# Reordering the per-engine schedules so that normalisation statistics, halo rows and filter steps start earlier in the wave loop

A Trainium2 kernel in raw Bass, reviewed for correctness before it was run.

## The reference

~~~python
import numpy as np
import jax
import jax.numpy as jnp
def _softmax(x, axis=-1):
    return jax.nn.softmax(x, axis=axis)
def _gelu(x):
    return jax.nn.gelu(x, approximate=True)
def _silu(x):
    return jax.nn.silu(x)
def _sigmoid(x):
    return jax.nn.sigmoid(x)
def _layernorm(x, axis=-1, eps=1e-05):
    m = jnp.mean(x, axis=axis, keepdims=True)
    v = jnp.var(x, axis=axis, keepdims=True)
    return (x - m) / jnp.sqrt(v + eps)
def _scatter_add(tgt, idx, src, axis=0):
    return tgt.at[idx].add(src)
def _segment_sum(src, seg, n):
    return jax.ops.segment_sum(src, seg, n)
kernel_name = 'mk_conv_preact_d2_conv_nchw256_r4_9e6244'
def setup_inputs(seed: int=0):
    np.random.seed(seed)
    _w = jnp.asarray
    def _rec_inputs():
        import jax
        import jax.numpy as jnp
        _gk = jax.random.key(seed)
        x = -0.000125 + 0.9999 * jax.random.normal(jax.random.fold_in(_gk, 1), (2, 64, 64, 64), jnp.float32)
        return x
    x = _rec_inputs()
    def _L0_conv_setup():
        import jax, jax.numpy as jnp
        import numpy as np
        B, N, D = (2, 64, 64)
        key = jax.random.key(seed)
        ks = jax.random.split(key, 9)
        s = 1.0 / np.sqrt(D)
        return {'pair_repr': jax.random.normal(ks[0], (B, N, N, D), dtype=jnp.float32), 'Wa': jax.random.uniform(ks[1], (D, D), jnp.float32, -s, s), 'ba': jax.random.uniform(ks[2], (D,), jnp.float32, -s, s), 'Wb': jax.random.uniform(ks[3], (D, D), jnp.float32, -s, s), 'bb': jax.random.uniform(ks[4], (D,), jnp.float32, -s, s), 'Wg': jax.random.uniform(ks[5], (D, D), jnp.float32, -s, s), 'bg': jax.random.uniform(ks[6], (D,), jnp.float32, -s, s), 'Wo': jax.random.uniform(ks[7], (D, D), jnp.float32, -s, s), 'bo': jax.random.uniform(ks[8], (D,), jnp.float32, -s, s)}
    _L0_conv_all = _L0_conv_setup()
    _L0_conv_in = {k: v for k, v in _L0_conv_all.items() if k in ('Wa', 'ba', 'Wb', 'bb', 'Wg', 'bg', 'Wo', 'bo')}
    del _L0_conv_all
    def _L1_conv_setup():
        import jax, jax.numpy as jnp
        import numpy as np
        from jax import lax
        B, C, H, W = (8, 64, 32, 32)
        KS = 4
        key = jax.random.key(seed)
        x = jax.random.normal(key, (B, C, H, W), dtype=jnp.float32)
        k1 = jnp.array([1.0, 3.0, 3.0, 1.0], dtype=jnp.float32)
        k2 = jnp.outer(k1, k1)
        k2 = k2 / k2.sum() * 4.0
        filt = jnp.broadcast_to(k2[None, None, :, :], (C, 1, KS, KS)).astype(jnp.float32)
        return {'x': x, 'filt': filt}
    _L1_conv_all = _L1_conv_setup()
    _L1_conv_in = {k: v for k, v in _L1_conv_all.items() if k in ('filt',)}
    del _L1_conv_all
    return {'x': x, 'L0_conv_Wa': _L0_conv_in['Wa'], 'L0_conv_ba': _L0_conv_in['ba'], 'L0_conv_Wb': _L0_conv_in['Wb'], 'L0_conv_bb': _L0_conv_in['bb'], 'L0_conv_Wg': _L0_conv_in['Wg'], 'L0_conv_bg': _L0_conv_in['bg'], 'L0_conv_Wo': _L0_conv_in['Wo'], 'L0_conv_bo': _L0_conv_in['bo'], 'L1_conv_filt': _L1_conv_in['filt']}
def reference(x, L0_conv_Wa, L0_conv_ba, L0_conv_Wb, L0_conv_bb, L0_conv_Wg, L0_conv_bg, L0_conv_Wo, L0_conv_bo, L1_conv_filt):
    import jax
    import jax.numpy as jnp
    def _L0_conv_ref(pair_repr, Wa, ba, Wb, bb, Wg, bg, Wo, bo):
        import jax, jax.numpy as jnp
        import numpy as np
        B, N, D = (2, 64, 64)
        a = pair_repr @ Wa + ba
        b = pair_repr @ Wb + bb
        g = jax.nn.sigmoid(pair_repr @ Wg + bg)
        ab = jnp.einsum('bijk,bikl->bijl', a, b)
        return g * ab @ Wo + bo
    def _L1_conv_ref(x, filt):
        import jax, jax.numpy as jnp
        import numpy as np
        from jax import lax
        B, C, H, W = (8, 64, 32, 32)
        KS = 4
        k = filt.shape[-1]
        c = x.shape[1]
        pad = k - 2
        p0 = (pad + 1) // 2
        p1 = pad // 2
        return lax.conv_general_dilated(x, filt, window_strides=(2, 2), padding=((p0, p1 + 1), (p0, p1 + 1)), lhs_dilation=(2, 2), dimension_numbers=('NCHW', 'OIHW', 'NCHW'), feature_group_count=c)
    def _gn(v, G=32, eps=1e-05):
        B_, C_, H_, W_ = v.shape
        g = v.reshape(B_, G, C_ // G, H_, W_)
        m = jnp.mean(g, axis=(2, 3, 4), keepdims=True)
        s = jnp.var(g, axis=(2, 3, 4), keepdims=True)
        return ((g - m) / jnp.sqrt(s + eps)).reshape(v.shape)
    def _ln_c(v, eps=1e-06):
        m = jnp.mean(v, axis=1, keepdims=True)
        s = jnp.var(v, axis=1, keepdims=True)
        return (v - m) / jnp.sqrt(s + eps)
    def _ln_t(v, eps=1e-05):
        m = jnp.mean(v, axis=-1, keepdims=True)
        s = jnp.var(v, axis=-1, keepdims=True)
        return (v - m) / jnp.sqrt(s + eps)
    def _to_tokens(v):
        B_, C_, H_, W_ = v.shape
        return v.reshape(B_, C_, H_ * W_).transpose(0, 2, 1)
    def _from_tokens(t, like):
        B_, C_, H_, W_ = like.shape
        return t.transpose(0, 2, 1).reshape(B_, C_, H_, W_)
    x = x + _L0_conv_ref(_gn(x), L0_conv_Wa, L0_conv_ba, L0_conv_Wb, L0_conv_bb, L0_conv_Wg, L0_conv_bg, L0_conv_Wo, L0_conv_bo)
    x = x + _L1_conv_ref(_gn(x), L1_conv_filt)
    return x
_drawn_inputs = setup_inputs
def setup_inputs(seed=0):
    import zlib
    import numpy as np
    out = dict(_drawn_inputs(seed))
    spreads = {}
    factors = {}
    for name, (base, spread) in spreads.items():
        noise = np.random.default_rng([zlib.crc32(name.encode()), seed]).standard_normal(out[name].shape)
        drawn = base * np.exp(spread * noise) if base else spread * noise
        out[name] = jnp.asarray(drawn.astype(out[name].dtype))
    for name, factor in factors.items():
        out[name] = (out[name] * factor).astype(out[name].dtype)
    return out
~~~

## The kernel before

This version passed the check below.

~~~python
import numpy as np
import concourse.bass as bass
from concourse import mybir
from contextlib import ExitStack
WAVES = 4
ROWS = 8
CH = 4
TAPS = 16
def place():
    p = np.arange(128)
    return p // 8, p % 8
def mask_columns():
    p = np.arange(128)
    c, q = place()
    average = (c[:, None] // 2 == c[None, :] // 2) / 16.0
    above = (p[:, None] == p[None, :] + 1) & (q[None, :] != 7)
    bottom = average * (q == 7)[None, :]
    return [m.astype(np.float32) for m in (average, np.eye(128), above, bottom)]
def parameter_columns(Wa, ba, Wb, bb, Wg, bg, Wo, bo, filt):
    order = (8 * np.arange(8)[None, :] + np.arange(8)[:, None]).reshape(64)
    wa = np.concatenate([Wa[:, order]] * 2, axis=0)
    wg, wb, wo = (np.concatenate([m] * 2, axis=0) for m in (Wg, Wb, Wo))
    cols = np.tile(np.stack([ba[order], bg], axis=1), (2, 1))
    rows = np.tile(np.concatenate([bb, bo])[None, :], (128, 1))
    channel = 16 * np.arange(WAVES)[None, :] + place()[0][:, None]
    taps = filt.reshape(64, TAPS)[channel].reshape(128, WAVES * TAPS)
    return [wa, wg, wb, wo, cols, rows, taps]
def preact_pair_mix_blur(nc, x, params, out):
    fp32 = mybir.dt.float32
    ALU = mybir.AluOpType
    ACT = mybir.ActivationFunctionType
    B, C, H, D = x.shape
    UNITS = 2 * WAVES
    LAST = WAVES - 1
    EPS = 1e-5
    def slab_view(image, w, b):
        return image[b, 16 * w:16 * w + 16, :, :].rearrange("c (q r) d -> (c q) (r d)", r=ROWS)
    ctx = ExitStack()
    with ctx:
        def sb(name, shape):
            return ctx.enter_context(nc.sbuf_tensor(name, shape, fp32))
        def pb(name, shape):
            return ctx.enter_context(nc.psum_tensor(name, shape, fp32))
        def sem(name):
            return ctx.enter_context(nc.semaphore(name))
        par = sb("par", [128, params.shape[1]])
        ends = np.cumsum([0, 128, 128, 128, 128, 64, 64, 64, 64, 2, 2 * D, WAVES * TAPS]).tolist()
        average, ident, above, bottom, W_A, W_G, W_B, W_O, bcol, brow, ftap = (
            par[:, a:b] for a, b in zip(ends, ends[1:]))
        MASKS = ends[2]
        bb = brow[:, 0:D].rearrange("p (b n d) -> p b n d", b=1, n=1)
        bo = brow[:, D:2 * D].rearrange("p (n d) -> p n d", n=1)
        ftap = ftap.rearrange("p (w a b) -> p w a b", w=WAVES, a=4)
        xs = sb("xs", [128, WAVES, 2, ROWS, D])
        gn = sb("gn", [128, WAVES, ROWS, 2, D])
        xb = sb("xb", [128, WAVES, 2, ROWS, D])
        rt = sb("rt", [128, WAVES, ROWS * 128])
        at = sb("at", [128, 2, 2, CH, D])
        bsb = sb("bsb", [128, 2, 2, CH, D])
        gate = sb("gate", [128, 2, 2, 256])
        zt = sb("zt", [128, WAVES, ROWS * 128])
        x1 = sb("x1", [128, WAVES, 2, ROWS + 1, D + 1])
        x1b = sb("x1b", [128, ROWS, D])
        y = sb("y", [128, WAVES, 2, ROWS, D])
        prod = sb("prod", [128, 2, 2, ROWS, D])
        part = sb("part", [128, 2, WAVES, 2, 6])
        mv = sb("mv", [128, 2, WAVES, 2, 2])
        minus = sb("minus", [128, 2, 2, WAVES, 2])
        nmu = minus[:, :, 0, :, :]
        dev = sb("dev", [128, 2, WAVES, 2])
        square = sb("square", [128, 2, WAVES, 2])
        veps = sb("veps", [128, 2, WAVES, 2])
        rstd = sb("rstd", [128, 2, WAVES, 2])
        coef = sb("coef", [128, WAVES, 2, 5])
        terms = sb("terms", [128, WAVES, 2, 5])
        beta = coef[:, :, :, 4]
        taps = terms[:, :, 0, 0:4]
        tsum = sb("tsum", [128, WAVES])
        diag = sb("diag", [128, 4, 128])
        half = sb("half", [128, 4])
        warm = sb("warm", [128, 1])
        zeros = sb("zeros", [128, 128])
        ps_ag = pb("ps_ag", [128, 2, 512])
        ps_ab = pb("ps_ab", [128, 2, 512])
        ps_ot = pb("ps_ot", [128, 2, 512])
        ps_f = pb("ps_f", [128, 512])
        ps_s = pb("ps_s", [128, 512])
        last_acc = ps_ab[:, 1, :].rearrange("p (r d) -> p r d", d=D)
        MEANS, SQUARES, COPY = 0, 16, 24
        def below(w):
            return (ps_ot[:, 0, 0:2 * D] if w == LAST else ps_f[:, 0:2 * D]).rearrange("p (b d) -> p b d", b=2)
        masks_in, params_in = sem("masks_in"), sem("params_in")
        xs_in = [[sem(f"xs_in{w}_{b}") for b in range(2)] for w in range(WAVES)]
        stored = sem("stored")
        half_set, zeros_set = sem("half_set"), sem("zeros_set")
        dve_step, pool_step = sem("dve_step"), sem("pool_step")
        to_stat, stat_done, veps_ready = sem("to_stat"), sem("stat_done"), sem("veps_ready")
        minus_ready = sem("minus_ready")
        rstd_done, gn0_ready, gn_ready, xb_ready = sem("rstd_done"), sem("gn0_ready"), sem("gn_ready"), sem("xb_ready")
        t_done, rt_ready, rt0_dve = sem("t_done"), sem("rt_ready"), sem("rt0_dve")
        a_done, at_ready = sem("a_done"), sem("at_ready")
        b_done, bsb_ready = sem("b_done"), sem("bsb_ready")
        g_done, gate_ready = sem("g_done"), sem("gate_ready")
        ab_done, zt_ready = sem("ab_done"), sem("zt_ready")
        o_done, x1_ready = sem("o_done"), sem("x1_ready")
        taps_ready, diag_ready, nt_ready = sem("taps_ready"), sem("diag_ready"), sem("nt_ready")
        tsum_ready = sem("tsum_ready")
        pad_ready, halo_done, halo_ready = sem("pad_ready"), sem("halo_done"), sem("halo_ready")
        coef_ready, prod_ready = sem("coef_ready"), sem("prod_ready")
        base0_ready, base1_ready = sem("base0_ready"), sem("base1_ready")
        right_ready = sem("right_ready")
        add_done, y_dve = sem("add_done"), sem("y_dve")
        last_base, last_sum, last_shift = sem("last_base"), sem("last_sum"), sem("last_shift")
        block = ctx.enter_context(nc.Block())
        XJOBS = [range(0, 1), range(1, 2), range(2, 4)]
        X1JOB = len(XJOBS)
        def nth(job, step):
            return 2 * job + step + 1
        def job_of(tile, job):
            k, ws = (0, XJOBS[job]) if job < X1JOB else (1, range(job - X1JOB, job - X1JOB + 1))
            cols = tile[:, k, ws.start:ws.stop]
            return cols.rearrange("p w b -> p (w b)") if len(cols.shape) == 3 else cols.rearrange("p w b s -> p (w b) s")
        def both_of(job):
            k, ws = (0, XJOBS[job]) if job < X1JOB else (1, range(job - X1JOB, job - X1JOB + 1))
            return minus[:, k, :, ws.start:ws.stop, :].rearrange("p s w b -> p s (w b)")
        def columns(job):
            return 2 * len(XJOBS[job]) if job < X1JOB else 2
        def unit_of(wave, n):
            return wave.rearrange("p (r t n x) -> p n t r x", r=ROWS, t=2, n=2)[:, n]
        def by_row(half):
            return half.rearrange("p t (r x) -> p t r x", r=ROWS)
        def rows_of(wave, n):
            return wave.rearrange("p (i r q) -> p i r q", r=ROWS, q=8)[:, :, 4 * n:4 * n + 4, :]
        def by_image(bank):
            return bank.rearrange("p (r i q) -> p i r q", r=4, q=8)
        @block.sync
        def _(sp):
            def load(w, b):
                sp.dma_start(xs[:, w, b, :, :].rearrange("p r d -> p (r d)"),
                             slab_view(x, w, b)).then_inc(xs_in[w][b], 16)
            load(0, 0)
            load(0, 1)
            sp.dma_start(par[:, 0:MASKS], params[:, 0:MASKS]).then_inc(masks_in, 16)
            for b in range(2):
                load(1, b)
            sp.dma_start(par[:, MASKS:], params[:, MASKS:]).then_inc(params_in, 16)
            for w in range(2, WAVES):
                for b in range(2):
                    load(w, b)
            def store(w, b):
                sp.dma_start(slab_view(out, w, b),
                             y[:, w, b, :, :].rearrange("p r d -> p (r d)")).then_inc(stored, 16)
            for w in range(LAST):
                for b in range(2):
                    sp.wait_ge(add_done, 2 * w + b + 1)
                    store(w, b)
            for b in range(2):
                sp.wait_ge(y_dve, b + 1)
                store(LAST, b)
            sp.wait_ge(stored, 16 * 2 * WAVES)
        @block.gpsimd
        def _(pool):
            own_steps = [0]
            def link(ins):
                own_steps[0] += 1
                ins.then_inc(pool_step, 1)
                pool.wait_ge(pool_step, own_steps[0])
            def inverse_root(job):
                pool.wait_ge(veps_ready, job + 1)
                nc.gpsimd.tensor_tensor(job_of(rstd, job), job_of(veps, job), half[:, 0:columns(job)],
                                        ALU.pow).then_inc(rstd_done, 1)
            def filter_coefs(w):
                inverse_root(X1JOB + w)
                pool.wait_ge(rstd_done, X1JOB + w + 1)
                pool.wait_ge(nt_ready, w + 1)
                last = nc.gpsimd.tensor_tensor(
                    coef[:, w, :, :], terms[:, w, :, :],
                    rstd[:, 1, w, :].rearrange("p (b o) -> p b o", o=1).broadcast_to([128, 2, 5]), ALU.mult)
                if w < LAST:
                    link(last)
                    last = nc.gpsimd.tensor_scalar(coef[:, w, :, 0], coef[:, w, :, 0], 1.0, 1.0, ALU.add, ALU.mult)
                last.then_inc(coef_ready, 1)
            def filter_base(w):
                pool.wait_ge(coef_ready, w + 1)
                nc.gpsimd.tensor_scalar(y[:, w, 0, :, :], x1[:, w, 0, 0:ROWS, 0:D], coef[:, w, 0, 0:1], beta[:, w, 0:1],
                                        ALU.mult, ALU.add).then_inc(base0_ready, 1)
            def normalise(w):
                for b in range(2):
                    last = nc.gpsimd.tensor_scalar(gn[:, w, :, b, :], xs[:, w, b, :, :], nmu[:, 0, w, b:b + 1],
                                                   rstd[:, 0, w, b:b + 1], ALU.add, ALU.mult)
                last.then_inc(gn_ready, 1)
            def add_bo(w):
                for b in range(2):
                    pool.wait_ge(xs_in[w][b], 16)
                    nc.gpsimd.tensor_tensor(xb[:, w, b, :, :], xs[:, w, b, :, :],
                                            bo.broadcast_to([128, ROWS, D]), ALU.add).then_inc(xb_ready, 1)
            def add_product(w, b, k):
                n = 2 * w + b
                pool.wait_ge(prod_ready, 2 * n + k + 1)
                return nc.gpsimd.tensor_tensor(y[:, w, b, :, :], y[:, w, b, :, :], prod[:, n % 2, k, :, :], ALU.add)
            def add_products(w, b):
                pool.wait_ge(right_ready, 2 * w + b + 1)
                link(add_product(w, b, 0))
                add_product(w, b, 1).then_inc(add_done, 1)
            nc.gpsimd.memset(half[:], -0.5).then_inc(half_set, 1)
            pool.wait_ge(half_set, 1)
            inverse_root(0)
            pool.wait_ge(params_in, 16)
            pool.wait_ge(gn0_ready, 2)
            add_bo(0)
            inverse_root(1)
            pool.wait_ge(rstd_done, 2)
            normalise(1)
            add_bo(1)
            add_bo(2)
            inverse_root(2)
            pool.wait_ge(rstd_done, 3)
            normalise(2)
            normalise(3)
            add_bo(3)
            pool.wait_ge(taps_ready, 1)
            for k in range(4):
                last = nc.gpsimd.tensor_scalar(diag[:, k, :], ident, taps[:, LAST, k:k + 1], 0.0, ALU.mult, ALU.add)
            last.then_inc(diag_ready, 1)
            filter_coefs(0)
            filter_base(0)
            add_products(0, 0)
            add_products(0, 1)
            filter_coefs(1)
            filter_base(1)
            add_products(1, 0)
            add_products(1, 1)
            filter_coefs(2)
            filter_base(2)
            filter_coefs(LAST)
            add_products(2, 0)
            pool.wait_ge(right_ready, 6)
            add_product(2, 1, 0).then_inc(add_done, 1)
        @block.scalar
        def _(act):
            act.wait_ge(half_set, 1)
            nc.scalar.activation(warm[:], half[:, 0:1], ACT.Sigmoid)
            def transposed_out(w, n):
                act.wait_ge(t_done, 2 * w + n + 1)
                nc.scalar.activation(rows_of(rt[:, w, :], n), by_image(ps_ot[:, n, :]), ACT.Copy).then_inc(rt_ready, 1)
            def a_out(g):
                act.wait_ge(a_done, g + 1)
                if g >= 2:
                    act.wait_ge(ab_done, g - 1)
                nc.scalar.activation(at[:, g % 2, :, :, :].rearrange("p b c j -> p b (c j)"), ps_ag[:, :, 0:256],
                                     ACT.Identity, bias=bcol[:, 0:1]).then_inc(at_ready, 1)
            def gate_out(g):
                act.wait_ge(g_done, g + 1)
                if g >= 2:
                    act.wait_ge(zt_ready, g - 1)
                nc.scalar.activation(gate[:, g % 2, :, :], ps_ag[:, :, 256:512], ACT.Sigmoid, bias=bcol[:, 1:2]).then_inc(gate_ready, 1)
            def halo_row(w):
                act.wait_ge(halo_done, w + 1)
                nc.scalar.activation(x1[:, w, :, ROWS, 0:D], below(w), ACT.Copy).then_inc(halo_ready, 1)
            def mean_column(w):
                act.wait_ge(minus_ready, X1JOB + w + 1)
                act.wait_ge(tsum_ready, 1)
                nc.scalar.activation(x1[:, w, :, :, D],
                                     nmu[:, 1, w, :].rearrange("p (b r) -> p b r", r=1).broadcast_to([128, 2, ROWS + 1]),
                                     ACT.Copy, scale=-1.0).then_inc(pad_ready, 1)
                nc.scalar.activation(terms[:, w, :, 4], nmu[:, 1, w, :], ACT.Copy,
                                     scale=tsum[:, w:w + 1]).then_inc(nt_ready, 1)
            def filter_base1(w):
                act.wait_ge(coef_ready, w + 1)
                if w >= 1:
                    act.wait_ge(right_ready, 2 * w)
                nc.scalar.activation(ps_f[:].rearrange("p (r d) -> p r d", d=D), x1[:, w, 1, 0:ROWS, 0:D], ACT.Identity,
                                     bias=beta[:, w, 1:2], scale=coef[:, w, 1, 0:1]).then_inc(base1_ready, 1)
            def filter_product(w, b, k):
                n = 2 * w + b
                act.wait_ge(coef_ready, w + 1)
                act.wait_ge(halo_ready, w + 1)
                if n >= 2:
                    act.wait_ge(add_done, n - 1)
                nc.scalar.activation(prod[:, n % 2, k, :, :], x1[:, w, b, 1:ROWS + 1, k:D + k], ACT.Copy,
                                     scale=coef[:, w, b, k + 2:k + 3]).then_inc(prod_ready, 1)
            transposed_out(0, 0)
            act.wait_ge(params_in, 16)
            for b in range(2):
                last = nc.scalar.activation(terms[:, :, b, 0:4].rearrange("p w (a b) -> p w a b", b=2),
                                            ftap[:, :, 1:4:2, 1:4:2], ACT.Copy)
            last.then_inc(taps_ready, 1)
            for g in range(UNITS):
                w, n = divmod(g, 2)
                if n == 0:
                    a_out(g)
                    if w >= 2:
                        halo_row(w - 2)
                        mean_column(w - 2)
                    gate_out(g)
                    if w >= 2:
                        filter_product(w - 2, 0, 0)
                else:
                    if 1 <= w < LAST:
                        transposed_out(w + 1, 0)
                    a_out(g)
                    if w >= 2:
                        filter_product(w - 2, 0, 1)
                    if w == 0:
                        transposed_out(w + 1, 0)
                    if w < LAST:
                        transposed_out(w + 1, 1)
                    gate_out(g)
                    if w >= 2:
                        filter_base1(w - 2)
                        filter_product(w - 2, 1, 0)
                        filter_product(w - 2, 1, 1)
            halo_row(LAST - 1)
            mean_column(LAST - 1)
            act.wait_ge(x1_ready, 2 * LAST + 1)
            nc.scalar.activation(last_acc, x1[:, LAST, 0, 0:ROWS, 0:D], ACT.Copy,
                                 scale=taps[:, LAST, 0:1]).then_inc(last_base, 1)
            mean_column(LAST)
            filter_product(LAST - 1, 0, 0)
            halo_row(LAST)
            filter_product(LAST - 1, 0, 1)
            filter_base1(LAST - 1)
            act.wait_ge(nt_ready, WAVES)
            act.wait_ge(halo_ready, WAVES)
            act.wait_ge(add_done, 2 * LAST - 2)
            nc.scalar.activation(prod[:, 1, 1, :, :], x1[:, LAST, 0, 1:ROWS + 1, 0:D], ACT.Identity,
                                 bias=terms[:, LAST, 0, 4:5], scale=taps[:, LAST, 2:3]).then_inc(last_shift, 1)
            filter_product(LAST - 1, 1, 0)
            act.wait_ge(coef_ready, WAVES)
            nc.scalar.activation(x1b[:], x1[:, LAST, 1, 0:ROWS, 0:D], ACT.Identity,
                                 bias=beta[:, LAST, 1:2]).then_inc(last_base, 1)
        @block.vector
        def _(dve):
            steps = [0]
            def link(ins):
                steps[0] += 1
                ins.then_inc(dve_step, 1)
                dve.wait_ge(dve_step, steps[0])
            def x_part(w, b):
                dve.wait_ge(xs_in[w][b], 16)
                return nc.vector.bn_stats(part[:, 0, w, b, :], xs[:, w, b, :, :].rearrange("p r d -> p (r d)"))
            def x1_part(w, b):
                dve.wait_ge(x1_ready, 2 * w + b + 1)
                ins = nc.vector.bn_stats(part[:, 1, w, b, :], x1[:, w, b, 0:ROWS, 0:D])
                if b == 1:
                    link(ins)
            def aggregate(job):
                for n in range(columns(job)):
                    last = nc.vector.bn_aggr(job_of(mv, job)[:, n, :], job_of(part, job)[:, n, :])
                last.then_inc(to_stat, 1)
            def deviation(job):
                n = columns(job)
                mean = ps_s[:, MEANS:MEANS + n]
                dve.wait_ge(stat_done, nth(job, 0))
                nc.vector.tensor_scalar(both_of(job), ps_s[:, MEANS:MEANS + 16].rearrange("p (s n) -> p s n", s=2)[:, :, 0:n],
                                        -1.0, None, ALU.mult).then_inc(minus_ready, 1)
                nc.vector.tensor_tensor(job_of(dev, job), job_of(mv, job)[:, :, 0], mean, ALU.subtract)
                link(nc.vector.tensor_tensor(ps_s[:, COPY:COPY + n], job_of(mv, job)[:, :, 0], mean, ALU.subtract))
                nc.vector.tensor_tensor(job_of(square, job), job_of(dev, job), ps_s[:, COPY:COPY + n],
                                        ALU.mult).then_inc(to_stat, 1)
            def variance(job):
                n = columns(job)
                dve.wait_ge(stat_done, nth(job, 1))
                nc.vector.scalar_tensor_tensor(job_of(veps, job), ps_s[:, SQUARES:SQUARES + n], EPS, both_of(job)[:, 1, :],
                                               ALU.add, ALU.subtract).then_inc(veps_ready, 1)
            def b_out(g):
                dve.wait_ge(b_done, g + 1)
                if g >= 2:
                    dve.wait_ge(ab_done, g - 1)
                nc.vector.tensor_tensor(
                    bsb[:, g % 2, :, :, :],
                    ps_ab[:, :, 256:512].rearrange("p b (c l) -> p b c l", l=D),
                    bb.broadcast_to([128, 2, CH, D]), ALU.add).then_inc(bsb_ready, 1)
            def z_out(g):
                w, n = divmod(g, 2)
                dve.wait_ge(gate_ready, g + 1)
                dve.wait_ge(ab_done, g + 1)
                nc.vector.tensor_tensor(unit_of(zt[:, w, :], n), by_row(ps_ab[:, :, 0:256]), by_row(gate[:, g % 2, :, :]),
                                        ALU.mult).then_inc(zt_ready, 1)
            def x1_out(w, b):
                if b == 0:
                    dve.wait_ge(o_done, w + 1)
                dve.wait_ge(xb_ready, 2 * w + b + 1)
                nc.vector.tensor_tensor(x1[:, w, b, 0:ROWS, 0:D], ps_ot[:, b, :].rearrange("p (r d) -> p r d", d=D),
                                        xb[:, w, b, :, :], ALU.add).then_inc(x1_ready, 1)
            def filter_right(w, b):
                dve.wait_ge((base0_ready, base1_ready)[b], w + 1)
                dve.wait_ge(pad_ready, w + 1)
                base = (y[:, w, 0, :, :], ps_f[:].rearrange("p (r d) -> p r d", d=D))[b]
                nc.vector.scalar_tensor_tensor(y[:, w, b, :, :], x1[:, w, b, 0:ROWS, 1:D + 1], coef[:, w, b, 1:2], base,
                                               ALU.mult, ALU.add).then_inc(right_ready, 1)
            def filter_right_both(w):
                dve.wait_ge(base1_ready, w + 1)
                dve.wait_ge(halo_ready, w + 1)
                acc = ps_f[:].rearrange("p (r d) -> p r d", d=D)
                link(nc.vector.scalar_tensor_tensor(acc, x1[:, w, 1, 0:ROWS, 1:D + 1], coef[:, w, 1, 1:2], acc,
                                                    ALU.mult, ALU.add))
                nc.vector.scalar_tensor_tensor(y[:, w, 1, :, :], x1[:, w, 1, 1:ROWS + 1, 1:D + 1], coef[:, w, 1, 3:4], acc,
                                               ALU.mult, ALU.add).then_inc(right_ready, 1)
            def last_tap(k):
                row, col = k // 2, k % 2
                link(nc.vector.scalar_tensor_tensor(last_acc, x1[:, LAST, 0, row:ROWS + row, col:D + col],
                                                    taps[:, LAST, k:k + 1], last_acc, ALU.mult, ALU.add))
            nc.vector.memset(zeros[:], 0.0).then_inc(zeros_set, 1)
            for b in range(2):
                last = x_part(0, b)
            link(last)
            aggregate(0)
            deviation(0)
            variance(0)
            x_part(1, 0)
            dve.wait_ge(rstd_done, 1)
            dve.wait_ge(minus_ready, 1)
            for n in range(2):
                for b in range(2):
                    last = nc.vector.tensor_scalar(gn[:, 0, 4 * n:4 * n + 4, b, :], xs[:, 0, b, 4 * n:4 * n + 4, :],
                                                   nmu[:, 0, 0, b:b + 1], rstd[:, 0, 0, b:b + 1], ALU.add, ALU.mult)
                last.then_inc(gn0_ready, 1)
            link(x_part(1, 1))
            dve.wait_ge(t_done, 2)
            for n in range(2):
                nc.vector.tensor_copy(rows_of(rt[:, 0, :], 1)[:, 8 * n:8 * n + 8],
                                      by_image(ps_ot[:, 1, :])[:, 8 * n:8 * n + 8]).then_inc(rt0_dve, 1)
            aggregate(1)
            x_part(2, 0)
            for g in range(UNITS):
                w, n = divmod(g, 2)
                if g == 0:
                    deviation(1)
                    b_out(0)
                    variance(1)
                    x_part(2, 1)
                    z_out(0)
                elif g == 1:
                    x_part(3, 0)
                    b_out(1)
                    link(x_part(3, 1))
                    aggregate(2)
                    dve.wait_ge(params_in, 16)
                    nc.vector.tensor_reduce(tsum[:], ftap[:, :, 1:4:2, 1:4:2], mybir.AxisListType.XY,
                                            ALU.add).then_inc(tsum_ready, 1)
                    z_out(1)
                elif n == 0:
                    job = 2 if g == 2 else X1JOB + w - 2
                    deviation(job)
                    variance(job)
                    b_out(g)
                    x1_out(w - 1, 0)
                    x1_out(w - 1, 1)
                    z_out(g)
                    if w >= 2:
                        filter_right(w - 2, 0)
                else:
                    if w == 1:
                        x1_part(w - 1, 0)
                        x1_part(w - 1, 1)
                    b_out(g)
                    if w > 1:
                        x1_part(w - 1, 0)
                    if w == LAST:
                        z_out(g)
                    if w > 1:
                        x1_part(w - 1, 1)
                    aggregate(X1JOB + w - 1)
                    if w < LAST:
                        z_out(g)
                    if w >= 2:
                        filter_right(w - 2, 1)
            job = X1JOB + LAST
            x1_out(LAST, 0)
            deviation(job - 1)
            x1_out(LAST, 1)
            variance(job - 1)
            x1_part(LAST, 0)
            x1_part(LAST, 1)
            aggregate(job)
            deviation(job)
            dve.wait_ge(last_base, 1)
            dve.wait_ge(pad_ready, WAVES)
            last_tap(1)
            variance(job)
            filter_right(LAST - 1, 0)
            dve.wait_ge(halo_ready, WAVES)
            last_tap(3)
            filter_right_both(LAST - 1)
            dve.wait_ge(last_shift, 1)
            link(nc.vector.tensor_tensor(last_acc, last_acc, prod[:, 1, 1, :, :], ALU.add))
            dve.wait_ge(rstd_done, job + 1)
            nc.vector.scalar_tensor_tensor(y[:, LAST, 0, :, :], last_acc, rstd[:, 1, LAST, 0:1], x1[:, LAST, 0, 0:ROWS, 0:D],
                                           ALU.mult, ALU.add).then_inc(y_dve, 1)
            dve.wait_ge(last_base, 2)
            dve.wait_ge(last_sum, 1)
            nc.vector.scalar_tensor_tensor(y[:, LAST, 1, :, :], ps_ag[:, 0, :].rearrange("p (r d) -> p r d", d=D),
                                           rstd[:, 1, LAST, 1:2], x1b[:], ALU.mult, ALU.add).then_inc(y_dve, 1)
        @block.tensor
        def _(pe):
            def idle_products(n, bank=ps_ab[:, 0, :]):
                for _ in range(n):
                    nc.tensor.matmul(bank[:, 0:128], zeros[:], zeros[:], start=True, stop=True)
            def stat_product(job, step):
                n = columns(job)
                pe.wait_ge(to_stat, nth(job, step))
                if step == 0:
                    if job >= 1:
                        pe.wait_ge(veps_ready, job)
                    nc.tensor.matmul(ps_s[:, MEANS:MEANS + 16].rearrange("p (s n) -> p s n", s=2)[:, :, 0:n], average,
                                     job_of(mv, job).rearrange("p n s -> p s n"), start=True,
                                     stop=True).then_inc(stat_done, 1)
                else:
                    pe.wait_ge(minus_ready, job + 1)
                    nc.tensor.matmul(ps_s[:, SQUARES:SQUARES + n], average, job_of(square, job), start=True,
                                     stop=True).then_inc(stat_done, 1)
            def transposes(w, n):
                if w == 0:
                    pe.wait_ge(gn0_ready, n + 1)
                else:
                    pe.wait_ge(gn_ready, w)
                    if w >= 2:
                        pe.wait_ge(x1_ready, 2 * w - 3 + n)
                for r in range(4):
                    last = nc.tensor.matmul(
                        ps_ot[:, n, 128 * r:128 * r + 128].rearrange("p (x t q) -> p t x q", t=2, q=8),
                        gn[:, w, 4 * n + r, :, :].rearrange("p b d -> p (b d)"),
                        ident.rearrange("p (t x q) -> p t x q", t=2, q=8), start=True, stop=True, is_transpose=True)
                last.then_inc(t_done, 1)
            def unit_images(g, b, t):
                w, n = divmod(g, 2)
                return rt[64 * b:64 * b + 64, w, 512 * n:512 * n + 512].rearrange(
                    "p (c t r q) -> p t c r q", c=CH, t=2, q=8)[:, t]
            def product_a(g):
                w = g // 2
                if g < 2:
                    pe.wait_ge(rt0_dve, g + 1)
                pe.wait_ge(rt_ready, 2 * w + 1)
                if g >= 1:
                    pe.wait_ge(gate_ready, g)
                for b in range(2):
                    for t in range(2):
                        last = nc.tensor.matmul(
                            ps_ag[64 * t:64 * t + 64, b, 0:256].rearrange("p (c j) -> p c j", c=CH),
                            W_A[64 * b:64 * b + 64, :],
                            unit_images(g, b, t).rearrange("p c r q -> p c (r q)"), start=True, stop=True)
                last.then_inc(a_done, 1)
            def product_b(g):
                if g >= 1:
                    pe.wait_ge(zt_ready, g)
                for c in range(CH):
                    for b in range(2):
                        for t in range(2):
                            last = nc.tensor.matmul(
                                ps_ab[64 * t:64 * t + 64, b, 256 + 64 * c:320 + 64 * c],
                                unit_images(g, b, t)[:, c].rearrange("p r q -> p (r q)"), W_B[64 * b:64 * b + 64, :],
                                start=True, stop=True)
                last.then_inc(b_done, 1)
            def product_g(g):
                pe.wait_ge(at_ready, g + 1)
                for b in range(2):
                    for t in range(2):
                        m = 64 * (b ^ t)
                        last = nc.tensor.matmul(
                            ps_ag[m:m + 64, t, 256:512].rearrange("p (r c q) -> p c r q", r=ROWS, q=8),
                            W_G[64 * b:64 * b + 64, :], unit_images(g, b, t), start=True, stop=True)
                last.then_inc(g_done, 1)
            def product_ab(g):
                pe.wait_ge(at_ready, g + 1)
                pe.wait_ge(bsb_ready, g + 1)
                for c in range(CH):
                    for b in range(2):
                        for t in range(2):
                            m, k = 64 * (b ^ t), slice(64 * t, 64 * t + 64)
                            last = nc.tensor.matmul(
                                ps_ab[m:m + 64, t, 0:256].rearrange("p (r c q) -> p c r q", r=ROWS, q=8)[:, c],
                                bsb[k, g % 2, b, c, :],
                                at[k, g % 2, b, c, :].rearrange("p (r q) -> p r q", q=8), start=True, stop=True)
                last.then_inc(ab_done, 1)
            def product_o(w):
                pe.wait_ge(zt_ready, 2 * w + 2)
                if w == LAST:
                    pe.wait_ge(x1_ready, 2 * LAST)
                else:
                    pe.wait_ge(rt_ready, 2 * w + 3)
                for r in range(ROWS):
                    for h in range(2):
                        for t in range(2):
                            last = nc.tensor.matmul(
                                ps_ot[64 * t:64 * t + 64, h ^ t, 64 * r:64 * r + 64],
                                zt[64 * h:64 * h + 64, w, 128 * r + 64 * t:128 * r + 64 * t + 64],
                                W_O[64 * h:64 * h + 64, :], start=True, stop=True)
                last.then_inc(o_done, 1)
            def halo(w):
                pe.wait_ge(x1_ready, 2 * w + 2)
                pe.wait_ge(to_stat, nth(X1JOB + w, 0))
                if 1 <= w < LAST:
                    pe.wait_ge(right_ready, 2 * w)
                mean = mv[:, 1, w, :, 0].rearrange("p (b d) -> p b d", d=1).broadcast_to([128, 2, D])
                nc.tensor.matmul(below(w), above, x1[:, w, :, 0, 0:D], start=True, stop=False)
                nc.tensor.matmul(below(w), bottom, mean, start=False, stop=True).then_inc(halo_done, 1)
            def last_product(k):
                row, col = k // 2, k % 2
                return nc.tensor.matmul(ps_ag[:, 0, :].rearrange("p (r d) -> p r d", d=D), diag[:, k, :],
                                        x1[:, LAST, 1, row:ROWS + row, col:D + col], start=(k == 0), stop=(k == 3))
            pe.wait_ge(zeros_set, 1)
            idle_products(10)
            pe.wait_ge(masks_in, 16)
            stat_product(0, 0)
            idle_products(2)
            stat_product(0, 1)
            idle_products(7)
            transposes(0, 0)
            transposes(0, 1)
            idle_products(4)
            pe.wait_ge(params_in, 16)
            for g in range(UNITS):
                w, n = divmod(g, 2)
                if g == 0:
                    product_a(g)
                    stat_product(1, 0)
                    product_b(g)
                    stat_product(1, 1)
                elif n == 0:
                    job = 2 if g == 2 else X1JOB + w - 2
                    product_a(g)
                    stat_product(job, 0)
                    if w >= 2:
                        halo(w - 2)
                    product_b(g)
                    stat_product(job, 1)
                    product_o(w - 1)
                elif g == 1 or w == LAST:
                    product_a(g)
                    product_b(g)
                    if g == 1:
                        transposes(w + 1, 0)
                        transposes(w + 1, 1)
                else:
                    transposes(w + 1, 0)
                    product_a(g)
                    product_b(g)
                    transposes(w + 1, 1)
                product_g(g)
                product_ab(g)
            idle_products(2, ps_ot[:, 0, :])
            product_o(LAST)
            stat_product(X1JOB + LAST - 1, 0)
            halo(LAST - 1)
            stat_product(X1JOB + LAST - 1, 1)
            idle_products(4)
            pe.wait_ge(diag_ready, 1)
            pe.wait_ge(gate_ready, UNITS)
            pe.wait_ge(x1_ready, 2 * WAVES)
            last_product(0)
            stat_product(X1JOB + LAST, 0)
            halo(LAST)
            stat_product(X1JOB + LAST, 1)
            pe.wait_ge(pad_ready, WAVES)
            last_product(1)
            pe.wait_ge(halo_ready, WAVES)
            last_product(2)
            last_product(3).then_inc(last_sum, 1)
def kernel(x, L0_conv_Wa, L0_conv_ba, L0_conv_Wb, L0_conv_bb, L0_conv_Wg, L0_conv_bg, L0_conv_Wo, L0_conv_bo,
           L1_conv_filt):
    import concourse.bacc as _bacc
    from concourse.bass_utils import run_bass_kernel_spmd as _run
    given = [np.asarray(a) for a in (L0_conv_Wa, L0_conv_ba, L0_conv_Wb, L0_conv_bb, L0_conv_Wg, L0_conv_bg,
                                     L0_conv_Wo, L0_conv_bo, L1_conv_filt)]
    arrays = {
        "x": np.ascontiguousarray(x),
        "params": np.ascontiguousarray(np.concatenate(mask_columns() + parameter_columns(*given), axis=1)),
    }
    nc = _bacc.Bacc("TRN2", target_bir_lowering=False, num_devices=1)
    args = [nc.dram_tensor(n, a.shape, mybir.dt.from_np(a.dtype), kind="ExternalInput").ap()
            for n, a in arrays.items()]
    out = nc.dram_tensor("out", arrays["x"].shape, mybir.dt.float32, kind="ExternalOutput").ap()
    preact_pair_mix_blur(nc, *args, out)
    return _run(nc, [arrays], core_ids=[0]).results[0]["out"]
~~~

## The change

The change keeps the arithmetic and moves work earlier in each engine's instruction stream. Statistics for the last two input waves and for the first two residual waves are multiplied on the tensor engine and turned into variances up to about one unit sooner. The mean column, halo row, second-image filter base and filter products then fill the gaps around the gate activations. On GpSimd, the coefficients of the next wave are computed between the product additions of the previous one, so the vector engine waits less for its filter bases.

~~~diff
--- before.py
+++ after.py
@@ -211,30 +211,32 @@
             inverse_root(1)
             pool.wait_ge(rstd_done, 2)
             normalise(1)
             add_bo(1)
-            add_bo(2)
             inverse_root(2)
             pool.wait_ge(rstd_done, 3)
             normalise(2)
             normalise(3)
+            add_bo(2)
             add_bo(3)
             pool.wait_ge(taps_ready, 1)
             for k in range(4):
                 last = nc.gpsimd.tensor_scalar(diag[:, k, :], ident, taps[:, LAST, k:k + 1], 0.0, ALU.mult, ALU.add)
             last.then_inc(diag_ready, 1)
             filter_coefs(0)
             filter_base(0)
             add_products(0, 0)
-            add_products(0, 1)
             filter_coefs(1)
             filter_base(1)
+            add_products(0, 1)
             add_products(1, 0)
-            add_products(1, 1)
+            pool.wait_ge(right_ready, 4)
+            link(add_product(1, 1, 0))
             filter_coefs(2)
             filter_base(2)
+            add_product(1, 1, 1).then_inc(add_done, 1)
+            add_products(2, 0)
             filter_coefs(LAST)
-            add_products(2, 0)
             pool.wait_ge(right_ready, 6)
             add_product(2, 1, 0).then_inc(add_done, 1)
         @block.scalar
         def _(act):
@@ -289,38 +291,38 @@
                 w, n = divmod(g, 2)
                 if n == 0:
                     a_out(g)
                     if w >= 2:
+                        mean_column(w - 2)
                         halo_row(w - 2)
-                        mean_column(w - 2)
+                        filter_base1(w - 2)
+                        filter_product(w - 2, 0, 0)
                     gate_out(g)
                     if w >= 2:
-                        filter_product(w - 2, 0, 0)
+                        filter_product(w - 2, 0, 1)
                 else:
                     if 1 <= w < LAST:
                         transposed_out(w + 1, 0)
                     a_out(g)
                     if w >= 2:
-                        filter_product(w - 2, 0, 1)
+                        filter_product(w - 2, 1, 0)
                     if w == 0:
                         transposed_out(w + 1, 0)
                     if w < LAST:
                         transposed_out(w + 1, 1)
                     gate_out(g)
                     if w >= 2:
-                        filter_base1(w - 2)
-                        filter_product(w - 2, 1, 0)
                         filter_product(w - 2, 1, 1)
+            mean_column(LAST - 1)
             halo_row(LAST - 1)
-            mean_column(LAST - 1)
             act.wait_ge(x1_ready, 2 * LAST + 1)
             nc.scalar.activation(last_acc, x1[:, LAST, 0, 0:ROWS, 0:D], ACT.Copy,
                                  scale=taps[:, LAST, 0:1]).then_inc(last_base, 1)
+            filter_product(LAST - 1, 0, 0)
             mean_column(LAST)
-            filter_product(LAST - 1, 0, 0)
-            halo_row(LAST)
             filter_product(LAST - 1, 0, 1)
             filter_base1(LAST - 1)
+            halo_row(LAST)
             act.wait_ge(nt_ready, WAVES)
             act.wait_ge(halo_ready, WAVES)
             act.wait_ge(add_done, 2 * LAST - 2)
             nc.scalar.activation(prod[:, 1, 1, :, :], x1[:, LAST, 0, 1:ROWS + 1, 0:D], ACT.Identity,
@@ -435,52 +437,53 @@
                     x_part(3, 0)
                     b_out(1)
                     link(x_part(3, 1))
                     aggregate(2)
+                    deviation(2)
+                    z_out(1)
+                    variance(2)
                     dve.wait_ge(params_in, 16)
                     nc.vector.tensor_reduce(tsum[:], ftap[:, :, 1:4:2, 1:4:2], mybir.AxisListType.XY,
                                             ALU.add).then_inc(tsum_ready, 1)
-                    z_out(1)
                 elif n == 0:
-                    job = 2 if g == 2 else X1JOB + w - 2
-                    deviation(job)
-                    variance(job)
                     b_out(g)
+                    if w >= 2:
+                        filter_right(w - 2, 0)
                     x1_out(w - 1, 0)
                     x1_out(w - 1, 1)
                     z_out(g)
-                    if w >= 2:
-                        filter_right(w - 2, 0)
+                    x1_part(w - 1, 0)
+                    if w == 1:
+                        x1_part(w - 1, 1)
+                        aggregate(X1JOB)
                 else:
-                    if w == 1:
-                        x1_part(w - 1, 0)
-                        x1_part(w - 1, 1)
                     b_out(g)
                     if w > 1:
-                        x1_part(w - 1, 0)
+                        x1_part(w - 1, 1)
+                        aggregate(X1JOB + w - 1)
+                    if w < LAST:
+                        deviation(X1JOB + w - 1)
+                    z_out(g)
                     if w == LAST:
-                        z_out(g)
-                    if w > 1:
-                        x1_part(w - 1, 1)
-                    aggregate(X1JOB + w - 1)
-                    if w < LAST:
-                        z_out(g)
-                    if w >= 2:
+                        filter_right(w - 2, 1)
+                        deviation(X1JOB + w - 1)
+                    else:
+                        variance(X1JOB + w - 1)
+                    if w == 2:
                         filter_right(w - 2, 1)
             job = X1JOB + LAST
             x1_out(LAST, 0)
-            deviation(job - 1)
             x1_out(LAST, 1)
             variance(job - 1)
             x1_part(LAST, 0)
             x1_part(LAST, 1)
             aggregate(job)
+            filter_right(LAST - 1, 0)
             deviation(job)
             dve.wait_ge(last_base, 1)
             dve.wait_ge(pad_ready, WAVES)
             last_tap(1)
             variance(job)
-            filter_right(LAST - 1, 0)
             dve.wait_ge(halo_ready, WAVES)
             last_tap(3)
             filter_right_both(LAST - 1)
             dve.wait_ge(last_shift, 1)
@@ -617,15 +620,16 @@
                     stat_product(1, 0)
                     product_b(g)
                     stat_product(1, 1)
                 elif n == 0:
-                    job = 2 if g == 2 else X1JOB + w - 2
                     product_a(g)
-                    stat_product(job, 0)
-                    if w >= 2:
-                        halo(w - 2)
+                    if w == 2:
+                        halo(0)
+                    elif w == LAST:
+                        stat_product(X1JOB + 1, 1)
                     product_b(g)
-                    stat_product(job, 1)
+                    if w == LAST:
+                        halo(1)
                     product_o(w - 1)
                 elif g == 1 or w == LAST:
                     product_a(g)
                     product_b(g)
@@ -637,14 +641,23 @@
                     product_a(g)
                     product_b(g)
                     transposes(w + 1, 1)
                 product_g(g)
+                if g == 1:
+                    stat_product(2, 0)
+                elif g == 3:
+                    stat_product(X1JOB, 0)
                 product_ab(g)
-            idle_products(2, ps_ot[:, 0, :])
+                if g == 1:
+                    stat_product(2, 1)
+                elif g == 3:
+                    stat_product(X1JOB, 1)
+                elif n == 1:
+                    stat_product(X1JOB + w - 1, 0)
+            idle_products(1, ps_ot[:, 0, :])
             product_o(LAST)
-            stat_product(X1JOB + LAST - 1, 0)
+            stat_product(X1JOB + LAST - 1, 1)
             halo(LAST - 1)
-            stat_product(X1JOB + LAST - 1, 1)
             idle_products(4)
             pe.wait_ge(diag_ready, 1)
             pe.wait_ge(gate_ready, UNITS)
             pe.wait_ge(x1_ready, 2 * WAVES)
~~~

## The check

The check is the build for the chip, then a run in the instruction-level simulator with its race detector on. The run must end, and the outputs must be finite and agree with the reference within bounds. The ways it can end:

A. it passes
B. a data race: two accesses to the same memory (SBUF, PSUM or DRAM) that nothing orders, a PSUM bank conflict among them
C. a semaphore race: a wait that different increments can meet, or an increment or clear that is not ordered with a wait and can change what the wait sees
D. deadlock or hang: instructions wait on each other for ever, whether the build finds the cycle, the simulator stops, or the run times out
E. NaN or inf turns up in an output or on the way
F. wrong values: finite, but they differ from the reference by more than the check allows
G. a read of memory that was never written or still holds another tile's data, or an access out of bounds
H. the build refuses the kernel: no space, an operand or instruction that the hardware rules do not allow, or a check of the builder such as low-precision accumulation
I. the chip stops the program with an error

## The review, before the run

All semaphores keep their meaning and, apart from one idle product fewer, only program order changes. The work is therefore to re-count the increments and re-check orderings that came only from position.

**Statistics chain.** The vector engine still alternates aggregate and deviation for jobs 0 to 6, so `to_stat` runs 1 to 14 in job order. The tensor engine issues (2,0) and (2,1) in g=1, (3,0) and (3,1) in g=3, and (4,0) at the end of g=5. Then come (4,1) in g=6, (5,0) after g=7, (5,1) after `product_o(LAST)`, and job 6. `stat_done` therefore still matches `nth`. Reuse of the `ps_s` bank is held by `pe.wait_ge(veps_ready, job)` and by `to_stat`.

**Deadlock, tightest points.**
- In g=1, `deviation(2)` needs `stat_done` 5. That product follows `product_g(1)`, which needs only `at_ready` 2. `product_ab(1)` needs `bsb_ready` 2, and `b_out(1)` runs earlier.
- In g=5, `variance(4)` needs `stat_done` 10, issued after `product_a(6)`. That needs `gate_ready` 6 and `rt_ready` 7, both from ScalarE's g=5, which waits for nothing later on VectorE.
- In g=6, `halo(1)` needs `right_ready` 2. `filter_right(0,1)` closes VectorE's g=5, before `b_out(6)`.
- In g=6, `filter_right(1,0)` needs `base0_ready` 2. GpSimd needs `veps_ready` 5, `nt_ready` 2 and `prod_ready` 2, all of which are reachable.
- In the tail, `filter_right(2,0)` needs `coef_ready` 3. GpSimd gets there after `right_ready` 4, `prod_ready` 7, `veps_ready` 6 and `nt_ready` 3. `mean_column(LAST)` then needs `minus_ready` 7, which follows without a cycle.

**Products.** ScalarE's order still gives `prod_ready` = 2n+k+1. `add_done` still runs (0,0), (0,1), (1,0), (1,1), (2,0), (2,1), as the store loop expects. The split of (1,1) has `link(add_product(1, 1, 0))`, so the second add sees the first. `last_shift` writes `prod[:, 1, 1]` after `add_done` 4, when its last reader is done.

**Input reads.** `normalise(2)` now precedes `add_bo(2)`, which used to wait for `xs_in`. The order still holds: `rstd_done` 3 follows `veps_ready` 3, whose statistics waited for those loads.

**`x1` regions.** `mean_column(w)` may now overlap `halo(w)` on the tensor engine. One writes column D and the other reads row 0, columns 0:D, so they are disjoint. The old version already left this pair unordered for wave 3. Row 8 is guarded by `halo_ready`, and column D by `pad_ready` or through `nt_ready` and `coef_ready`.

**`ps_ot`.** `idle_products(1, ps_ot[:, 0, :])` follows `product_ab(7)`, which waited for `bsb_ready` 8. That comes after both `x1_out(2, ...)` reads. `halo(LAST)` comes after `x1_ready` 8.

**`ps_ab`, `ps_ag`.** The `zt_ready`, `bsb_ready`, `at_ready` and `gate_ready` guards are unchanged. `last_acc` is written after `x1_ready` 7, which follows `z_out(7)`.

**Least trusted place: `ps_f` on ScalarE.** In g=4 and g=6, `halo_row(w)` reads `below(w)`, and `filter_base1(w)` then overwrites the whole bank. The old order had a `filter_product` between them, with `act.wait_ge(halo_ready, w + 1)`. Now the newest ScalarE signal that `coef_ready` depends on is `nt_ready`, which `mean_column` raises before `halo_row`. The pair is a write after a read on one in-order engine, not a read after a write. ScalarE's queue is strict FIFO, as the Trainium skill's PSUM page states, so the earlier read should stay ahead of the later write. A detector that demands a semaphore even here would report it. Across engines the bank is covered: `halo_done` before the read, `base1_ready` before VectorE, and `right_ready` 2w before the next halo.

**Other.** Shapes, operands, PSUM allocation (eight banks) and rounding order are unchanged. No new read of unwritten bytes appears, and each counted semaphore keeps a single producing engine.

Chances: A 0.78, B 0.13, C 0.01, D 0.04, E 0.01, F 0.01, G 0.01, H 0.01, I 0.00.

Forecast: A

## The result

The version failed with a data race.

~~~text
RaceCondition: Single-core race (core 0)
WRITE(ps_f) without proper synchronization with prior op READ(ps_f) which is Activation instruction #20, but this WRITE is only synchronized with Activation instructions through #19.
Prior Instruction I-230 : ACT Activation wait:S[halo_done]>=1 out=[dt.float32@x1_set+520:[[4680, 128], [585, 2], [1, 64]]] in=[dt.float32@ps_f_set:[[512, 128], [1, 128]], 0, 1, 0] func=ActivationFunctionType.Copy  update:S[halo_ready]++1
Current Instruction I-232 : ACT Activation wait:S[coef_ready]>=1 out=[dt.float32@ps_f_set:[[512, 128], [1, 512]]] in=[dt.float32@x1_set+585:[[4680, 128], [65, 8], [1, 64]], dt.float32@coef_set+9:[[40, 128], [5, 1]], dt.float32@coef_set+5:[[40, 128], [1, 1]], 0] func=ActivationFunctionType.Identity  update:S[base1_ready]++1
~~~

## The repair

A later version passed the same check. Against the failing version:

~~~diff
--- before.py
+++ after.py
@@ -269,6 +269,7 @@
                                      scale=tsum[:, w:w + 1]).then_inc(nt_ready, 1)
             def filter_base1(w):
                 act.wait_ge(coef_ready, w + 1)
+                act.wait_ge(halo_ready, w + 1)
                 if w >= 1:
                     act.wait_ge(right_ready, 2 * w)
                 nc.scalar.activation(ps_f[:].rearrange("p (r d) -> p r d", d=D), x1[:, w, 1, 0:ROWS, 0:D], ACT.Identity,
~~~

## Why

The fault is in `@block.scalar`, in the even branch of the wave loop. The change puts these calls in a row after `a_out(g)`: `mean_column(w - 2)`, `halo_row(w - 2)`, `filter_base1(w - 2)`. `halo_row` reads `below(w)`, which is `ps_f[:, 0:2 * D]` for every wave but the last. `filter_base1` then writes all 512 columns of `ps_f`. Both run on ScalarE, and no wait makes the write start after the read has finished.

The message can be counted out. ScalarE's activations before g=4 are:
- 1 for `warm`, 1 for `transposed_out(0, 0)` and 2 for `terms`, giving 4;
- 2 in g=0, giving 6;
- 4 in g=1, giving 10;
- 2 in g=2, giving 12;
- 4 in g=3, giving 16.

In g=4, `a_out` is #17, the two activations of `mean_column(0)` are #18 and #19, and `halo_row(0)` is #20. The reported write is `filter_base1(0)`. The operands agree: `x1_set+520` is 8 * 65, row 8 of wave 0, and the write waits on `coef_ready` 1.

The phrase "only synchronized with Activation instructions through #19" follows from the waits. `filter_base1(0)` has only `act.wait_ge(coef_ready, w + 1)`. `coef_ready` 1 comes from `filter_coefs(0)` on GpSimd, which waits for `nt_ready` 1. Activation #19 raises `nt_ready` 1. So `coef_ready` proves that ScalarE finished #19 and says nothing about #20.

In the wave loop the passing version ordered the pair in more than one way, and the change removed them all. Two of them were:
- `filter_base1` came after `filter_product(w - 2, 0, 0)`, whose `act.wait_ge(halo_ready, w + 1)` waits for the read to finish.
- `halo_row` came before `mean_column`, so `nt_ready`, and through it `coef_ready`, was raised by a later activation than the read. By the "through #19" wording, the detector would have counted the read as covered. Keeping only that old order was not run.

By the code, g=6 has the same gap. `filter_base1(1)` waits for `coef_ready` 2 and `right_ready` 2. The first follows `mean_column(1)`, which precedes `halo_row(1)`. The second comes from `filter_right(0, 1)`. The run stopped at wave 0, so this was not run. The tail is covered, because `filter_product(LAST - 1, 0, 0)` waits for `halo_ready` 3 before `filter_base1(LAST - 1)`.

The repair is the single added line `act.wait_ge(halo_ready, w + 1)` in `filter_base1`. `halo_row(w)` itself raises `halo_ready` on completion, so the overwrite cannot begin until the copy is done. It covers waves 0 and 1, and for wave 2 it repeats a wait already met. It cannot deadlock, because `halo_row(w)` stands earlier on the same engine in all three places. This is a real ordering, not a way to quiet the detector.

No other line changed, and the repaired version passed. The reordered statistics, the GpSimd splits and the new order of the vector engine therefore had no part in the failure, and they pass this check. The evidence does not show whether the overwrite would really have overtaken the read, in simulated time or on a chip.

## On a chip

Not settled by anything shown. The Trainium skill's page "PSUM — Partial Sum Buffer" calls ScalarE's queue strict FIFO, which favours the older read, but no page measures a write that follows a read of the same PSUM bytes on ScalarE. If the write did get ahead, the code shows the harm: row `ROWS` of `x1` would silently receive filter-base values in place of halo values.

## The review in hindsight

The review named the exact pair, the lost `halo_ready` wait, and the reason `coef_ready` no longer covers the read. It even placed both affected units, g=4 and g=6. It then forecast A with 0.13 on B.

The step that misled the forecast is: "ScalarE's queue is strict FIFO, as the Trainium skill's PSUM page states, so the earlier read should stay ahead of the later write." The FIFO statement is on the page, but order in a queue does not by itself show that the earlier instruction has completed when the later one starts. The review said that a detector might demand a semaphore here, yet the forecast of A rested on the detector accepting program order for a write after a read.

The kernel's own text argued against relying on this. It waits on semaphores that the same engine raises. `link` does so on two engines, and ScalarE does so with `act.wait_ge(halo_ready, w + 1)` in `filter_product` and `act.wait_ge(nt_ready, WAVES)`. Those cases are reads after writes, so they did not settle a write after a read. They did show that program order alone was not trusted here.

The review had also seen that the passing version kept a semaphore between this very pair. That version's pass therefore gave no evidence that the pair was safe without one.

## What to carry to other kernels

When calls are reordered on one engine, list the waits that each moved instruction used to inherit from calls between it and its predecessor, and check that each buffer reuse still has one. Program order on ScalarE did not count as an ordering for a write after a read of the same PSUM bytes in this check. For a wait that passes through another engine, find the latest instruction of the waiting engine whose semaphore that chain waited for: the chain shows nothing about the waiting engine's instructions after that one.
